# Layer-normed residual chain of attention, gated and recurrent mixers for 32 sequences

A Trainium2 kernel in raw Bass, and a series of changes to it. Each change is traced through the code, then its result is given.

A prologue block folds weights and pooled tokens into per-sequence keys, biases and values, and turns the weights through PSUM. The main block then runs 16 turns; each turn carries two sequences in two slots, each with its own arena of SBUF scratch and four of the eight PSUM banks. The sync engine loads inputs and stores `Y`, the tensor engine does transposes and matmuls, the scalar and vector engines empty PSUM, and GpSimd adds biases and takes powers. Counting semaphores that only grow order the engines: `once` and `nth` wait for a turn's base count plus a position within the turn, and `link` orders dependent instructions of one engine.

## The inputs

The reference program's inputs, by name, type and shape:

~~~text
x: float32 [32, 256, 256]
ctx_1024: float32 [32, 256, 256]
mask_BxS2_bf1: bool [32, 256]
L0_attn_Wq: float32 [256, 1024]
L0_attn_bq: float32 [1024]
L0_attn_Wk: float32 [256, 1024]
L0_attn_bk: float32 [1024]
L0_attn_Wv: float32 [256, 1024]
L0_attn_bv: float32 [1024]
L0_attn_Wo: float32 [1024, 256]
L0_attn_bo: float32 [256]
L0_xattn_igate_w: float32 [8, 768]
L0_xattn_igate_b: float32 [8]
L0_xattn_fgate_w: float32 [8, 768]
L0_xattn_fgate_b: float32 [8]
L0_xattn_out_w: float32 [256]
L0_ffn_w_gate: float32 [1024, 256]
L0_ffn_w_up: float32 [1024, 256]
L0_ffn_w_down: float32 [256, 1024]
L1_attn_norm_w: float32 [256]
L1_attn_norm_b: float32 [256]
L1_attn_in_w: float32 [256, 1024]
L1_attn_in_b: float32 [1024]
L1_attn_conv_w: float32 [512, 4]
L1_attn_conv_b: float32 [512]
L1_attn_bc_w: float32 [512, 32]
L1_attn_bc_b: float32 [32]
L1_attn_dtr_w: float32 [512, 16]
L1_attn_dtr_b: float32 [16]
L1_attn_dt_w: float32 [16, 512]
L1_attn_dt_b: float32 [512]
L1_attn_out_w: float32 [512, 256]
L1_attn_out_b: float32 [256]
L1_xattn_Wq: float32 [256, 256]
L1_xattn_bq: float32 [256]
L1_xattn_Wkv: float32 [256, 512]
L1_xattn_bkv: float32 [512]
L1_xattn_Wp: float32 [256, 256]
L1_xattn_bp: float32 [256]
L1_ffn_weight: float32 [256, 256]
~~~

## The kernel

This version passes the check below. Parts that the changes do not touch are left out, as marked.

~~~python
from contextlib import ExitStack
import numpy as np
import concourse.bass as bass
from concourse import mybir
B, S, D = 32, 256, 256
P = 128
TB, KC = S // P, D // P
SLOTS = 2
TURNS = B // SLOTS
AH, AD = 16, 64
POOL = 4
INNER = AH * AD
IC = INNER // P
HC = AH * POOL
MH, MD = 8, 32
FI = 1024
FC = FI // P
CH, CB = 512, 4
NS = 16
TAPS = 4
XH, XD = 16, 16
QB = 4
EPS = 1e-5
MAGIC = 1.5 * 2.0 ** 23
NEG = -1e30
LNS = 7
K_DVE = 190
# ... lines 28 to 51 left out
def build(nc, a, out):
    f32, bf16 = mybir.dt.float32, mybir.dt.bfloat16
    ALU, ACT, AX = mybir.AluOpType, mybir.ActivationFunctionType, mybir.AxisListType
    MUL, ADD, SUB, MAX, MIN = ALU.mult, ALU.add, ALU.subtract, ALU.max, ALU.min
    V, T, G, A = nc.vector, nc.tensor, nc.gpsimd, nc.scalar
    keys_d = nc.dram_tensor("keys_d", (B, P, KC * HC), f32, kind="Internal").ap()
    kbias_d = nc.dram_tensor("kbias_d", (B, HC), f32, kind="Internal").ap()
    vals_d = nc.dram_tensor("vals_d", (B, AH, POOL, D), f32, kind="Internal").ap()
    ctx = ExitStack()
    with ctx:
        ctx.enter_context(nc.allow_non_contiguous_dma(reason="small vectors of the prologue"))
        def sb(name, shape, dt=f32):
            return ctx.enter_context(nc.sbuf_tensor(name, shape, dt))
        def sem(name):
            return ctx.enter_context(nc.semaphore(name))
        PS = ctx.enter_context(nc.psum_tensor("PS", [P, 8, 512], f32))
# ... lines 68 to 136 left out
        with ExitStack() as early:
            def tmp(name, shape, dt=f32):
                return early.enter_context(nc.sbuf_tensor(name, shape, dt))
            XG = 4
            NX = B // XG
# ... lines 142 to 169 left out
            def _(g):
                for t in (bcdW, wq4, wk4, qb4, kb4, gw, bcdb):
                    G.memset(t[:], 0.0)
                for t in (onesm, onesrow, ones8):
                    G.memset(t[:], 1.0)
                G.memset(chmean[:], 1.0 / CH)
                G.memset(mhalf[:], -0.5).then_inc(tiles_set, 1)
                for k in range(NX):
                    if k >= 2:
                        g.wait_ge(pooled, k - 1)
                    g.dma_start(xall[:, k % 2], a_tok[:, XG * k:XG * (k + 1)]).then_inc(x_loaded[k % 2], 16)
            @block.sync
            def _(sp):
                sp.wait_ge(tiles_set, 1)
                def load(dst, src):
                    loads[0] += 1
                    sp.dma_start(dst, src).then_inc(w_loaded, 16)
                def row(name, lo=0, n=D):
                    return a[name][lo:lo + n].rearrange("(a n) -> a n", a=1).broadcast_to([P, n])
                def col(name):
                    return a[name].rearrange("(p a) -> p a", a=1)
# ... lines 191 to 241 left out
                for b in range(B):
                    sp.dma_start(vals_d[b].rearrange("h c n -> c h n"),
                                 valsT[POOL * b:POOL * (b + 1), :, :]).then_inc(folded_stored, 16)
                sp.wait_ge(folded_stored, 16 * (2 + B))
            @block.tensor
            def _(pe):
                pe.wait_ge(w_loaded, 16 * loads[0])
                for k in range(NX):
                    pe.wait_ge(x_loaded[k % 2], 16 * (k // 2 + 1))
                    for b in range(XG):
                        col = POOL * (XG * k + b)
                        for kc in range(KC):
                            for tb in range(TB):
                                last = T.matmul(PS[:, 0, kc * P + col:kc * P + col + POOL],
                                                xall[:, k % 2, b, tb, kc * P:(kc + 1) * P], poolm[:, tb, :],
                                                start=(tb == 0), stop=(tb == TB - 1))
                    last.then_inc(pooled, 1)
                for q in range(4):
                    for u in range(2):
                        for kc in range(KC):
                            j = 2 * q + u
                            last = T.transpose(PS[:, 1 + q, (u * 2 + kc) * P:(u * 2 + kc + 1) * P],
                                               Wq[:, kc, j * P:(j + 1) * P], ident[:])
                    last.then_inc(wq_turned, 1)
                pe.wait_ge(sum_kept, 1)
                pe.wait_ge(wq_kept, 4)
                for m in range(4):
                    W = (Wk, Wva)[m // 2]
                    for u in range(4):
                        j = 4 * (m % 2) + u
                        for kc in range(KC):
                            last = T.matmul(PS[:, 1 + m, u * P:(u + 1) * P], W[:, kc, j * P:(j + 1) * P],
                                            sumT[:, kc, :], start=(kc == 0), stop=(kc == KC - 1))
                    last.then_inc(kv_made, 1)
                pe.wait_ge(kv_kept, 4)
                for r in range(IC):
                    if r >= 2:
                        pe.wait_ge(keys_kept, r - 1)
                    for u in range(2):
                        rows = slice(AD * u, AD * (u + 1))
                        for kc in range(KC):
                            last = T.matmul(PS[:, 1 + 2 * (r % 2) + u, kc * P:(kc + 1) * P],
                                            WqT[rows, r, kc * P:(kc + 1) * P], kT[rows, r, :],
                                            start=True, stop=True)
                    last.then_inc(keys_made, 1)
                pe.wait_ge(keys_kept, IC)
                for r in range(4):
                    if r >= 2:
                        pe.wait_ge(kbias_kept, r - 1)
                    for u in range(4):
                        h = 4 * r + u
                        rows = slice(AD * (h % 2), AD * (h % 2) + AD)
                        last = T.matmul(PS[0:1, 1 + 2 * (r % 2) + u % 2, (u // 2) * P:(u // 2 + 1) * P], bqT[rows, h // 2:h // 2 + 1],
                                        kT[rows, h // 2, :], start=True, stop=True)
                    last.then_inc(kbias_made, 1)
                pe.wait_ge(kbias_kept, 4)
                for r in range(IC):
                    if r >= 2:
                        pe.wait_ge(vals_kept, r - 1)
                    for u in range(2):
                        rows = slice(AD * u, AD * (u + 1))
                        last = T.matmul(PS[:, 1 + 2 * (r % 2) + u, 0:D], vT[rows, r, :], Wo[rows, r, :],
                                        start=True, stop=True)
                    last.then_inc(vals_made, 1)
                for c in range(3 * KC):
                    last = T.transpose(PS[:, 5, c * 64:(c + 1) * 64], gw[:, c * P:(c + 1) * P], ident[0:64, 0:64])
                last.then_inc(gates_turned, 1)
                pe.wait_ge(sign_made, 1)
                for oc in range(2):
                    for kc in range(KC):
                        last = T.transpose(PS[:, 6, kc * D + oc * P:kc * D + (oc + 1) * P],
                                           sg1[:, oc, kc * P:(kc + 1) * P], ident[:])
                last.then_inc(sign_turned, 1)
                pe.wait_ge(vals_kept, IC)
                for n in range(3):
# ... lines 317 to 320 left out
                    for half in range(2):
                        if n:
                            pe.wait_ge(tern_kept, 2 * n - 1 + half)
                        at = 2048 * (1 + half)
                        for q in range(FC):
                            if n < 2:
                                src = wtb[:, q * D + half * P:q * D + (half + 1) * P]
                            else:
                                src = wtb[:, half * FI + q * P:half * FI + (q + 1) * P]
                            last = T.transpose(banks16[:, at + q * P:at + (q + 1) * P], src, identb[:])
                        last.then_inc(tern_turned, 1)
            @block.scalar
            def _(act):
                act.wait_ge(w_loaded, 16 * loads[0])
                for q in range(4):
                    act.wait_ge(wq_turned, q + 1)
                    A.activation(WqT[:, 2 * q:2 * q + 2, :],
                                 PS[:, 1 + q, :].rearrange("p (u n) -> p u n", u=2), ACT.Copy).then_inc(wq_kept, 1)
                for m in range(4):
                    act.wait_ge(kv_made, m + 1)
                    dst, bias = ((kT, bkT), (vT, bvT))[m // 2]
                    for u in range(4):
                        j = 4 * (m % 2) + u
                        last = A.activation(dst[:, j, :], PS[:, 1 + m, u * P:(u + 1) * P], ACT.Identity,
                                            bias=bias[:, j:j + 1])
                    last.then_inc(kv_kept, 1)
                for r in range(IC):
                    act.wait_ge(keys_made, r + 1)
                    for u in range(2):
                        for kc in range(KC):
                            last = A.activation(keysS[:, :, kc, 2 * r + u, :],
                                                PS[:, 1 + 2 * (r % 2) + u, kc * P:(kc + 1) * P]
                                                .rearrange("p (b c) -> p b c", c=POOL),
                                                ACT.Copy)
                    last.then_inc(keys_kept, 1)
                for r in range(4):
                    act.wait_ge(kbias_made, r + 1)
                    for u in range(4):
                        last = A.activation(kbS[:, :, 4 * r + u, :],
                                            PS[0:1, 1 + 2 * (r % 2) + u % 2, (u // 2) * P:(u // 2 + 1) * P]
                                            .rearrange("p (b c) -> p b c", c=POOL), ACT.Copy)
                    last.then_inc(kbias_kept, 1)
                for r in range(IC):
                    act.wait_ge(vals_made, r + 1)
                    at = 1 + 2 * (r % 2)
                    A.activation(valsT[:, 2 * r:2 * r + 2, :], PS[:, at:at + 2, 0:D], ACT.Copy).then_inc(vals_kept, 1)
                for n in range(3):
                    for half in range(2):
                        act.wait_ge(tern_turned, 2 * n + half + 1)
                        at = 2048 * (1 + half)
                        src = banks16[:, at:at + FI]
                        if n < 2:
                            last = A.activation((wgT, wuT)[n][:, half, :], src, ACT.Copy)
                        else:
                            last = A.activation(wdT[:, :, half * P:(half + 1) * P],
                                                src.rearrange("p (q n) -> p q n", q=FC), ACT.Copy)
                        last.then_inc(tern_kept, 1)
            @block.vector
            def _(dve):
                count = [0]
                def link(ins):
                    count[0] += 1
                    ins.then_inc(pro_dve, 1)
                    dve.wait_ge(pro_dve, count[0])
                dve.wait_ge(tiles_set, 1)
                dve.wait_ge(w_loaded, 16 * loads[0])
                dve.wait_ge(pooled, NX)
                V.tensor_copy(sumT[:], PS[:, 0, 0:KC * P].rearrange("p (k n) -> p k n", k=KC)).then_inc(sum_kept, 1)
                V.tensor_copy(identb[:], ident[:])
                link(V.tensor_scalar(sg1[:], sgr[:], 0.0, -1.0, ALU.is_lt, MUL))
                V.scalar_tensor_tensor(sg1[:], sgr[:], 0.0, sg1[:], ALU.is_gt, ADD).then_inc(sign_made, 1)
                V.tensor_tensor(kb4[:], kb4[:], krow[:].broadcast_to([P, QB]), ADD)
                V.tensor_tensor(qb4[:], qb4[:], qrow[:].broadcast_to([P, QB]), ADD)
                V.tensor_scalar(cw[:], cw[:], 0.5, None, MUL)
                V.tensor_scalar(cb[:], cb[:], 0.5, None, MUL)
                dve.wait_ge(gates_turned, 1)
                gps = PS[:, 5, 0:3 * KC * 64].rearrange("p (s k n) -> p s k n", s=3, k=KC)
                V.tensor_copy(gxT[:], gps[:, 0])
                link(V.tensor_copy(gcT[:], gps[:, 1]))
                V.tensor_tensor(gcT[:], gcT[:], gps[:, 2], ADD)
                dve.wait_ge(sign_turned, 1)
                V.tensor_copy(sgT[:], PS[:, 6, :].rearrange("p (k n) -> p k n", k=KC))
                dve.wait_ge(kv_made, 4)
                for n in range(3):
                    dve.wait_ge(raw_loaded, 16 * (n + 1))
                    V.tensor_reduce(wsum[:, n:n + 1], wraw[:], axis=AX.X, op=ADD,
                                    apply_absolute_value=True).then_inc(mean_summed, 1)
                    dve.wait_ge(mean_summed_all, n + 1)
                    link(V.tensor_scalar(wsc[:, n:n + 1], PS[:, 7, 0:1], 1.0 / (FI * D), 1e-5, MUL, MAX))
                    link(V.reciprocal(wsum[:, 3:4], wsc[:, n:n + 1]))
                    V.tensor_scalar(wt1, wraw[:], wsum[:, 3:4], 0.5, MUL, ALU.is_gt)
                    link(V.tensor_scalar(wraw[:], wraw[:], wsum[:, 3:4], -0.5, MUL, ALU.is_lt))
                    if n:
                        dve.wait_ge(tern_turned, 2 * n)
                    V.tensor_tensor(wtb[:], wt1, wraw[:], SUB).then_inc(tern_made, 1)
                    dve.wait_ge(tern_made, n + 1)
        def pair(name, shape, dt=f32):
            return [sb(f"{name}{s}", shape, dt) for s in range(SLOTS)]
# ... lines 419 to 427 left out
        X = pair("X", [P, TB, D])
        XB = pair("XB", [P, TB, D])
        R = pair("R", [P, TB, D])
# ... lines 431 to 434 left out
        arena = [sb(f"arena{s}", [P, 12 * 1024]) for s in range(SLOTS)]
        def carve(s, at, *dims):
            n = int(np.prod(dims))
            flat = arena[s][:, at:at + n]
            if len(dims) == 1:
                return flat
            names = " ".join("abcd"[:len(dims)])
            return flat.rearrange(f"p ({names}) -> p {names}", **dict(zip("abcd", dims)))
        SC = [carve(s, 0, TB, AH, POOL) for s in range(SLOTS)]
        AM = [carve(s, 128, TB, AH) for s in range(SLOTS)]
        AT = [carve(s, 256, S) for s in range(SLOTS)]
        FX = [carve(s, 0, S) for s in range(SLOTS)]
        FA = [carve(s, 256, S) for s in range(SLOTS)]
        LF = [carve(s, 512, S) for s in range(SLOTS)]
        CS = [carve(s, 768, S) for s in range(SLOTS)]
        GM = [carve(s, 1024, 2, S) for s in range(SLOTS)]
        RM = [carve(s, 1536, S) for s in range(SLOTS)]
        GT = [carve(s, 1792, 2, TB, MH) for s in range(SLOTS)]
        EM = [carve(s, 1824, TB, MH) for s in range(SLOTS)]
        NR = [carve(s, 1840, TB, MH) for s in range(SLOTS)]
        HM = [carve(s, 1856, TB * MH) for s in range(SLOTS)]
        HV = [carve(s, 1872, TB * MH) for s in range(SLOTS)]
        VA = [carve(s, 1888, TB, MH, MD + 1) for s in range(SLOTS)]
        HH = [carve(s, 2416, TB, MH, MD) for s in range(SLOTS)]
        HQ = [carve(s, 2928, TB, MH, MD) for s in range(SLOTS)]
        DC = [carve(s, 3440, MH, 384) for s in range(SLOTS)]
        CC = [carve(s, 6512, MH, 384) for s in range(SLOTS)]
        QF = [carve(s, 0, TB, D) for s in range(SLOTS)]
        QB16 = [carve(s, 512, 256).bitcast(bf16).rearrange("p (t n) -> p t n", t=TB) for s in range(SLOTS)]
        QT16 = [carve(s, 768, 256).bitcast(bf16).rearrange("p (k n) -> p k n", k=KC) for s in range(SLOTS)]
        TH = [carve(s, 1024, FI) for s in range(SLOTS)]
# ... lines 466 to 468 left out
        PADDED = S + TAPS - 1
        XP = [carve(s, 0, CB, PADDED) for s in range(SLOTS)]
        XC = [carve(s, 1040, CB, S) for s in range(SLOTS)]
        XA = [carve(s, 2064, CB, S) for s in range(SLOTS)]
        ZG = [carve(s, 3088, CB, S) for s in range(SLOTS)]
        DT = [carve(s, 4112, CB, S) for s in range(SLOTS)]
        BCR = [carve(s, 5136, S) for s in range(SLOTS)]
        AB = [[carve(s, 5392 + 1024 * k, CB, S) for k in range(2)] for s in range(SLOTS)]
        BX = [carve(s, 7440, CB, S) for s in range(SLOTS)]
        HS = [carve(s, 8464, CB, S) for s in range(SLOTS)]
        YC = [[carve(s, 9488 + 1024 * k, CB, S) for k in range(2)] for s in range(SLOTS)]
        Q4 = [carve(s, 0, QB, S) for s in range(SLOTS)]
        K4 = [carve(s, 1024, QB, S) for s in range(SLOTS)]
        VX = [carve(s, 2048, TB, XH, XD + 1) for s in range(SLOTS)]
        MX = [carve(s, 2592, TB, XH) for s in range(SLOTS)]
        MT = [carve(s, 2624, S) for s in range(SLOTS)]
        PT = [[carve(s, 2880 + 512 * k, TB, S) for k in range(2)] for s in range(SLOTS)]
        OR = [carve(s, 3904, TB, XH) for s in range(SLOTS)]
        AO = [carve(s, 3936, TB, XH, XD) for s in range(SLOTS)]
        def bank(s, k, n=1):
            return PS[:, 4 * s + k, :] if n == 1 else PS[:, 4 * s + k:4 * s + k + n, :].rearrange("p b n -> p (b n)")
        def sems(*names):
            return [sem(n) for n in names]
        x_in = [sem(f"x_in{s}") for s in range(SLOTS)]
        c_in = [sem(f"c_in{s}") for s in range(SLOTS)]
        y_out = [sem(f"y_out{s}") for s in range(SLOTS)]
        (x_turned, x_kept, c_turned, c_kept, sc_made, sc_less_max, sc_exp, att_made, att_turned, att_kept,
         att_out, att_res) = sems("x_turned", "x_kept", "c_turned", "c_kept", "sc_made", "sc_less_max", "sc_exp",
# ... lines 497 to 515 left out
         xp_made, xp_res) = sems(
            "x4_ready", "x4_turned", "x4_kept", "q4_made", "k4_made", "q4_kept", "k4_kept", "v_made", "vx_made",
            "mneg_made", "s_made", "mx_made", "mx_turned", "mt_kept", "mt_placed", "q4_full", "st_made", "pt_made",
            "xo_made", "ao_made", "ao_turned", "ao_kept", "xproj_made", "xproj_res")
        x5_ready, x5_turned, x5_kept, y_made, y_ready = sems("x5_ready", "x5_turned", "x5_kept", "y_made", "y_ready")
        pads_set = sem("pads_set")
        passed = sem("passed")
        x3_ready = sem("x3_ready")
        dve_chain, act_chain, pool_chain = sem("dve_chain"), sem("act_chain"), sem("pool_chain")
        Y = pair("Y", [P, TB, D])
        PAIR = range(SLOTS)
        def once(eng, what, i, s):
            eng.wait_ge(what, i * SLOTS + (s + 1))
        def nth(eng, what, i, per_turn, n):
            eng.wait_ge(what, i * per_turn + n)
        def settled(eng):
            eng.sem_inc(passed, 1)
        block = ctx.enter_context(nc.Block())
        x_seq = a["x"].rearrange("b (t p) d -> b p t d", p=P)
        c_seq = a["ctx_1024"].rearrange("b (t p) d -> b p t d", p=P)
        y_seq = out.rearrange("b (t p) d -> b p t d", p=P)
        XLOADS, CLOADS = 4 * 16, 2 * 16
        @block.sync
        def _(sp):
            def load_x(s, b):
                sp.dma_start(xin[s][:], x_seq[b]).then_inc(x_in[s], 16)
                sp.dma_start(keys[s][:], keys_d[b].rearrange("p (k n) -> p k n", k=KC)).then_inc(x_in[s], 16)
                sp.dma_start(kbias[s][:], kbias_d[b].rearrange("(a n) -> a n", a=1)).then_inc(x_in[s], 16)
                sp.dma_start(vals[s][:], vals_d[b].rearrange("h c n -> (h c) n")).then_inc(x_in[s], 16)
            def load_c(s, b):
                sp.dma_start(cin[s][:], c_seq[b]).then_inc(c_in[s], 16)
                sp.dma_start(mrow[s][:], a["mask"][b].rearrange("(a n) -> a n", a=1)).then_inc(c_in[s], 16)
            def store(s, b, i):
                once(sp, y_ready, i, s)
                settled(sp)
                sp.dma_start(y_seq[b], Y[s][:]).then_inc(y_out[s], 16)
            for s in PAIR:
                load_x(s, s)
                load_c(s, s)
            with sp.Fori(0, TURNS - 1) as i:
                for s in PAIR:
                    once(sp, att_out, i, s)
                    settled(sp)
                    nth(sp, x_added, i, 3 * SLOTS, s + 1)
                    settled(sp)
                    load_x(s, i * SLOTS + (SLOTS + s))
                for s in PAIR:
                    once(sp, c_turned, i, s)
                    once(sp, va_made, i, s)
                    once(sp, mneg_made, i, s)
                    settled(sp)
                    load_c(s, i * SLOTS + (SLOTS + s))
                for s in PAIR:
                    store(s, i * SLOTS + s, i)
            for s in PAIR:
                store(s, B - SLOTS + s, TURNS - 1)
            for s in PAIR:
                sp.wait_ge(y_out[s], 16 * TURNS)
        @block.gpsimd
        def _(g):
            with g.Fori(0, TURNS) as i:
                def pow_half(s, k):
                    nth(g, ln_var, i, LNS * SLOTS, SLOTS * k + s + 1)
                    G.tensor_tensor(rstd[s][:], rstd[s][:], mhalf[:, 0:TB], ALU.pow).then_inc(ln_rstd, 1)
                def add_bias(s, src, bias):
                    for tb in range(TB):
                        last = G.tensor_tensor(XB[s][:, tb, :], src[s][:, tb, :], bias[:], ADD)
                    last.then_inc(x_added, 1)
                for s in PAIR:
                    g.wait_ge(x_in[s], i * XLOADS + XLOADS)
                    add_bias(s, xin, bo_b)
                for s in PAIR:
                    g.wait_ge(c_in[s], i * CLOADS + CLOADS)
                    settled(g)
                    G.memset(VA[s][:, :, :, MD:MD + 1], 1.0)
                    for tb in range(TB):
                        last = G.tensor_copy(VA[s][:, tb, :, 0:MD], cin[s][:, tb, :].rearrange("p (h d) -> p h d", d=MD))
                    last.then_inc(va_made, 1)
                for s in PAIR:
                    pow_half(s, 0)
                for s in PAIR:
                    nth(g, decay_made, i, 4 * SLOTS, 4 * (s + 1))
                    settled(g)
                    for at in (0, 256):
                        last = G.affine_select(out=DC[s][:, :, at:at + P], in_=DC[s][:, :, at:at + P],
                                               compare_op=ALU.is_ge, fill=0.0, base=0,
                                               pattern=[[0, MH], [1, P]], channel_multiplier=-1)
                    last.then_inc(decay_masked, 1)
                for s in PAIR:
                    once(g, hv_made, i, s)
                    G.tensor_tensor(HV[s], HV[s], mhalf[:], ALU.pow).then_inc(hr_made, 1)
                for s in PAIR:
                    pow_half(s, 1)
                for s in PAIR:
                    pow_half(s, 2)
                for s in PAIR:
                    G.memset(XP[s][:, :, 0:TAPS - 1], 0.0)
                    for k in range(2):
                        last = G.memset(AB[s][k][:, :, 0:1], 0.0)
                    last.then_inc(pads_set, 1)
                for s in PAIR:
                    once(g, x3_ready, i, s)
                    add_bias(s, X, ob_b)
                for s in PAIR:
                    pow_half(s, 3)
                for s in PAIR:
                    pow_half(s, 4)
                for s in PAIR:
                    once(g, x4_ready, i, s)
                    add_bias(s, X, bp_b)
                for s in PAIR:
                    pow_half(s, 5)
                for s in PAIR:
                    pow_half(s, 6)
        @block.scalar
        def _(act):
            K_ACT = 2 * SLOTS
            with act.Fori(0, TURNS) as i:
                count = [0]
                def link(ins):
                    count[0] += 1
                    ins.then_inc(act_chain, 1)
                    act.wait_ge(act_chain, i * K_ACT + count[0])
                def keep(dst, ps, made, kept, s, n=1):
                    once(act, made, i, s)
                    A.activation(dst, ps, ACT.Copy).then_inc(kept, 1)
                def turned(s, k=0):
                    return bank(s, k).rearrange("p (k n) -> p k n", k=KC)
# ... lines 644 to 758 left out
        def _(pe):
            with pe.Fori(0, TURNS) as i:
                def turn(s, src, made, k=0):
                    for kc in range(KC):
                        for tb in range(TB):
                            last = T.transpose(bank(s, k)[:, kc * S + tb * P:kc * S + (tb + 1) * P],
                                               src[:, tb, kc * P:(kc + 1) * P], ident[:])
                    last.then_inc(made, 1)
                def product(dst, lhs, rhs, n):
                    for k in range(n):
                        last = T.matmul(dst, lhs(k), rhs(k), start=(k == 0), stop=(k == n - 1))
                    return last
                def toks(tb):
                    return slice(tb * P, (tb + 1) * P)
                for s in PAIR:
                    pe.wait_ge(x_in[s], i * XLOADS + XLOADS)
# ... lines 775 to 777 left out
                for s in PAIR:
                    once(pe, x_kept, i, s)
                    for tb in range(TB):
                        dst = bank(s, 1)[:, tb * HC:(tb + 1) * HC]
                        for kc in range(KC):
                            T.matmul(dst, xT[s][:, kc, toks(tb)], keys[s][:, kc, :], start=(kc == 0), stop=False)
                        last = T.matmul(dst, onesrow[:], kbias[s][:], start=False, stop=True)
                    last.then_inc(sc_made, 1)
                for s in PAIR:
                    once(pe, att_made, i, s)
                    settled(pe)
                    for tb in range(TB):
                        last = T.transpose(bank(s, 2)[0:HC, toks(tb)], SC[s][:, tb].rearrange("p h c -> p (h c)"), ident[:])
                    last.then_inc(att_turned, 1)
                for s in PAIR:
                    once(pe, att_kept, i, s)
                    for tb in range(TB):
                        last = T.matmul(bank(s, 3)[:, tb * D:(tb + 1) * D], AT[s][0:HC, toks(tb)], vals[s][:],
                                        start=True, stop=True)
                    last.then_inc(att_out, 1)
# ... lines 798 to 805 left out
                        T.matmul(dst, gxT[:, kc, :], xT[s][:, kc, :], start=(kc == 0), stop=False)
                    for kc in range(KC):
                        last = T.matmul(dst, gcT[:, kc, :], cT[s][:, kc, :], start=False, stop=(kc == KC - 1))
                    last.then_inc(gates_made, 1)
                for s in PAIR:
                    once(pe, gm_made, i, s)
                    settled(pe)
                    for g2 in range(2):
                        for tb in range(TB):
                            at = 256 + (2 * g2 + tb) * MH
                            last = T.transpose(bank(s, 1)[:, at:at + MH], GM[s][0:MH, g2, toks(tb)], ident[0:MH, 0:MH])
                    last.then_inc(gm_turned, 1)
                for s in PAIR:
# ... lines 819 to 825 left out
                for s in PAIR:
                    once(pe, em_made, i, s)
                    def scores(h):
                        rows, kc = slice(MD * (h % 4), MD * (h % 4) + MD), h // 4
                        if h >= 2:
                            nth(pe, cc_made, i, MH * SLOTS, MH * s + h - 1)
                        T.matmul(bank(s, h % 2)[:, 0:S], cT[s][rows, kc, 0:P], xT[s][rows, kc, :], start=True, stop=True)
                        T.matmul(bank(s, h % 2)[:, S:S + P], cT[s][rows, kc, P:S], xT[s][rows, kc, P:S],
                                 start=True, stop=True).then_inc(qk_made, 1)
                    scores(0)
# ... lines 836 to 838 left out
                    for h in range(MH):
                        nth(pe, cc_made, i, MH * SLOTS, MH * s + h + 1)
                        at = slice(h * (MD + 1), (h + 1) * (MD + 1))
                        T.matmul(bank(s, 2)[:, at], CC[s][:, h, 0:P], VA[s][:, 0, h, :], start=True, stop=True)
                        T.matmul(bank(s, 3)[:, at], CC[s][:, h, P:S], VA[s][:, 0, h, :], start=True, stop=False)
                        last = T.matmul(bank(s, 3)[:, at], CC[s][:, h, S:S + P], VA[s][:, 1, h, :], start=False, stop=True)
# ... lines 845 to 907 left out
                    def cast(n):
                        dst = bank(s, 2 + n % 2)
                        T.matmul(dst[:, 0:S], sel[:, n, :], BCR[s][0:32], start=True, stop=True)
                        T.matmul(dst[:, S:], sel[:, NS + n, :], BCR[s][0:32], start=True, stop=True).then_inc(bc_cast, 1)
# ... lines 912 to 922 left out
                for s in PAIR:
                    once(pe, g_made, i, s)
                    for tb in range(TB):
                        last = product(bank(s, 2)[:, tb * D:(tb + 1) * D], lambda c: XA[s][:, c, toks(tb)],
                                       lambda c: moW[:, c, :], CB)
                    last.then_inc(mo_made, 1)
# ... lines 929 to 931 left out
                for s in PAIR:
                    once(pe, x4_kept, i, s)
                    for q in range(QB):
                        last = product(bank(s, 2, 2)[:, q * S:(q + 1) * S], lambda k: wq4[:, k, q, :],
                                       lambda k: xT[s][:, k, :], KC)
                    last.then_inc(q4_made, 1)
                    once(pe, mneg_made, i, s)
                    for q in range(QB):
                        dst = bank(s, 0, 2)[:, q * S:(q + 1) * S]
                        for kc in range(KC):
# ... lines 942 to 944 left out
                for s in PAIR:
                    once(pe, q4_kept, i, s)
                    for sb_ in range(TB):
                        last = product(bank(s, 2)[:, sb_ * D:(sb_ + 1) * D], lambda k: cT[s][:, k, toks(sb_)],
                                       lambda k: Wv[:, k, :], KC)
                    last.then_inc(v_made, 1)
                for s in PAIR:
                    once(pe, k4_kept, i, s)
                    once(pe, vx_made, i, s)
                    for r in range(TB * QB):
                        tb, j = divmod(r, QB)
                        if r >= 2:
                            nth(pe, mx_made, i, TB * QB * SLOTS, TB * QB * s + r - 1)
                        rows = slice(32 * j, 32 * j + 32)
                        for q in range(QB):
                            last = T.matmul(bank(s, 2 * (r % 2), 2)[:, q * S:(q + 1) * S], Q4[s][rows, q, toks(tb)],
                                            K4[s][rows, q, :], start=True, stop=True)
                        last.then_inc(s_made, 1)
                for s in PAIR:
                    nth(pe, mx_made, i, TB * QB * SLOTS, TB * QB * (s + 1))
                    settled(pe)
                    for tb in range(TB):
                        last = T.transpose(bank(s, 0)[0:XH, toks(tb)], MX[s][:, tb, :], ident[:])
                    last.then_inc(mx_turned, 1)
                for s in PAIR:
                    once(pe, mt_kept, i, s)
                    for q in range(QB):
                        last = T.matmul(bank(s, 2, 2)[:, q * S:(q + 1) * S], maxrow[:, q, :], MT[s][0:XH],
                                        start=True, stop=True)
                    last.then_inc(mt_placed, 1)
                for s in PAIR:
                    once(pe, q4_full, i, s)
                    def shifted(h):
                        rows = slice(32 * (h % 4), 32 * (h % 4) + 32)
                        if h >= 2:
                            nth(pe, pt_made, i, XH * SLOTS, XH * s + h - 1)
                        for sb_ in range(TB):
                            last = T.matmul(bank(s, h % 2)[:, sb_ * S:(sb_ + 1) * S], K4[s][rows, h // 4, toks(sb_)],
                                            Q4[s][rows, h // 4, :], start=True, stop=True)
                        last.then_inc(st_made, 1)
                    shifted(0)
                    shifted(1)
                    for h in range(XH):
                        nth(pe, pt_made, i, XH * SLOTS, XH * s + h + 1)
                        for tb in range(TB):
                            last = product(bank(s, 2 + tb)[:, h * (XD + 1):(h + 1) * (XD + 1)],
                                           lambda k: PT[s][h % 2][:, k, toks(tb)], lambda k: VX[s][:, k, h, :], TB)
                        last.then_inc(xo_made, 1)
                        if h + 2 < XH:
# ... lines 994 to 997 left out
                for s in PAIR:
                    once(pe, ao_kept, i, s)
                    for tb in range(TB):
                        last = product(bank(s, 1)[:, tb * D:(tb + 1) * D], lambda k: xT[s][:, k, toks(tb)],
                                       lambda k: Wp[:, k, :], KC)
                    last.then_inc(xp_made, 1)
# ... lines 1004 to 1006 left out
                for s in PAIR:
                    once(pe, x5_kept, i, s)
                    for tb in range(TB):
                        last = product(bank(s, 3)[:, tb * D:(tb + 1) * D], lambda k: xT[s][:, k, toks(tb)],
                                       lambda k: sgT[:, k, :], KC)
                    last.then_inc(y_made, 1)
        @block.vector
        def _(dve):
            with dve.Fori(0, TURNS) as i:
                count = [0]
                def link(ins):
                    count[0] += 1
                    ins.then_inc(dve_chain, 1)
                    dve.wait_ge(dve_chain, i * K_DVE + count[0])
                def ln_stats(s, src):
                    for tb in range(TB):
                        last = V.bn_stats(stats[s][:, tb, :], src[:, tb, :])
                    link(last)
                    settled(dve)
                    for tb in range(TB):
                        last = V.bn_aggr(mv[s][:, tb, :], stats[s][:, tb, :])
                    link(last)
                    V.tensor_scalar(rstd[s][:], mv[s][:, :, 1], EPS, None, ADD).then_inc(ln_var, 1)
                def ln_apply(s, src, dst, k, ready=None):
                    nth(dve, ln_rstd, i, LNS * SLOTS, SLOTS * k + s + 1)
                    for tb in range(TB):
                        last = V.tensor_scalar(dst[:, tb, :], src[:, tb, :], mv[s][:, tb, 0:1], rstd[s][:, tb:tb + 1],
                                               SUB, MUL)
                    if ready is None:
                        link(last)
                    else:
                        last.then_inc(ready, 1)
                        once(dve, ready, i, s)
                def residual(s, ps, base, k):
                    link(V.tensor_tensor(R[s][:], ps.rearrange("p (t n) -> p t n", t=TB), base[s][:], ADD))
                    ln_stats(s, R[s])
                for s in PAIR:
                    once(dve, sc_made, i, s)
                    link(V.scalar_tensor_tensor(SC[s].rearrange("p t h c -> p (t h c)"), bank(s, 1)[:, 0:TB * HC],
                                                AD ** -0.5, amask[:], MUL, ADD))
                    link(V.tensor_reduce(AM[s], SC[s], axis=AX.X, op=MAX))
                    V.tensor_tensor(SC[s].rearrange("p t h c -> p (t h) c"), SC[s].rearrange("p t h c -> p (t h) c"),
                                    AM[s].rearrange("p t h -> p (t h)").unsqueeze(2).broadcast_to([P, TB * AH, POOL]),
                                    SUB).then_inc(sc_less_max, 1)
                for s in PAIR:
                    once(dve, sc_exp, i, s)
                    link(V.tensor_reduce(AM[s], SC[s], axis=AX.X, op=ADD))
                    link(V.reciprocal(AM[s], AM[s]))
                    V.tensor_tensor(SC[s].rearrange("p t h c -> p (t h) c"), SC[s].rearrange("p t h c -> p (t h) c"),
# ... lines 1056 to 1192 left out
                for s in PAIR:
                    nth(dve, dt_soft, i, 2 * SLOTS, 2 * (s + 1))
                    V.tensor_scalar(DT[s], DT[s], 0.001, 0.1, MAX, MIN).then_inc(dt_made, 1)
                for s in PAIR:
                    once(dve, dtm_made, i, s)
# ... lines 1198 to 1229 left out
                        last = V.tensor_tensor(VX[s][:, sb_, :, 0:XD],
                                               bank(s, 2)[:, sb_ * D:(sb_ + 1) * D].rearrange("p (h d) -> p h d", d=XD),
                                               bv_b[:].rearrange("p (h d) -> p h d", d=XD), ADD)
                    last.then_inc(vx_made, 1)
                for s in PAIR:
                    for r in range(TB * QB):
                        tb, j = divmod(r, QB)
                        nth(dve, s_made, i, TB * QB * SLOTS, TB * QB * s + r + 1)
                        V.tensor_reduce(MX[s][:, tb].rearrange("p (q j) -> p j q", j=4)[:, j],
                                        bank(s, 2 * (r % 2), 2).rearrange("p (q n) -> p q n", q=QB), axis=AX.X, op=MAX,
                                        negate=True).then_inc(mx_made, 1)
                for s in PAIR:
                    once(dve, mt_placed, i, s)
                    V.tensor_tensor(Q4[s].rearrange("p q n -> p (q n)"), bank(s, 2, 2),
                                    Q4[s].rearrange("p q n -> p (q n)"), ADD).then_inc(q4_full, 1)
                for s in PAIR:
                    nth(dve, xo_made, i, XH * SLOTS, XH * (s + 1))
                    ps = PS[:, 4 * s + 2:4 * s + 4, 0:XH * (XD + 1)].rearrange("p t (h d) -> p t h d", h=XH)
                    link(V.reciprocal(OR[s], ps[:, :, :, XD]))
                    for tb in range(TB):
# ... lines 1250 to 1256 left out
                for s in PAIR:
                    ln_apply(s, R[s], X[s], 5, x5_ready)
                for s in PAIR:
                    once(dve, y_made, i, s)
                    residual(s, bank(s, 3), X, 6)
                for s in PAIR:
                    dve.wait_ge(y_out[s], i * 16)
                    ln_apply(s, R[s], Y[s], 6, y_ready)
                assert count[0] == K_DVE, count[0]
_INS = {"x": "x", "ctx_1024": "ctx_1024", "mask_BxS2_bf1": "mask"}
def kernel(**inputs):
    import concourse.bacc as _bacc
    from concourse.bass_utils import run_bass_kernel_spmd as _run
    nc = _bacc.Bacc("TRN2", target_bir_lowering=False, num_devices=1)
    arrays, args = {}, {}
    for name, v in {**inputs, **constants()}.items():
# ... lines 1273 to 1276 left out
        args[_INS.get(name, name)] = nc.dram_tensor(f"in_{name}", v.shape, mybir.dt.from_np(v.dtype),
                                                    kind="ExternalInput").ap()
    out = nc.dram_tensor("out_dram", (B, S, D), mybir.dt.float32, kind="ExternalOutput").ap()
# ... lines 1280 to 1283 left out
~~~

## The check

Each version is built for the chip and then run in the instruction-level simulator with its race detector on. The run must end, and the outputs must be finite and agree with the reference within bounds. A version can fail by a data race (a PSUM bank conflict among them), a semaphore race, a deadlock, NaN or inf, wrong values, a read of memory that it has not written, or a refusal by the build. The simulator fills memory that was never written with NaN and refuses most reads of bytes that still belong to an earlier tile.

## Change 1, to the kernel above

This one passes the check and is taken as given; some later changes start from it.

~~~diff
--- before.py
+++ after.py
@@ -519,7 +519,6 @@
             "xo_made", "ao_made", "ao_turned", "ao_kept", "xproj_made", "xproj_res")
         x5_ready, x5_turned, x5_kept, y_made, y_ready = sems("x5_ready", "x5_turned", "x5_kept", "y_made", "y_ready")
         pads_set = sem("pads_set")
-        passed = sem("passed")
         x3_ready = sem("x3_ready")
         dve_chain, act_chain, pool_chain = sem("dve_chain"), sem("act_chain"), sem("pool_chain")
         Y = pair("Y", [P, TB, D])
@@ -528,8 +527,6 @@
             eng.wait_ge(what, i * SLOTS + (s + 1))
         def nth(eng, what, i, per_turn, n):
             eng.wait_ge(what, i * per_turn + n)
-        def settled(eng):
-            eng.sem_inc(passed, 1)
         block = ctx.enter_context(nc.Block())
         x_seq = a["x"].rearrange("b (t p) d -> b p t d", p=P)
         c_seq = a["ctx_1024"].rearrange("b (t p) d -> b p t d", p=P)
@@ -547,7 +544,6 @@
                 sp.dma_start(mrow[s][:], a["mask"][b].rearrange("(a n) -> a n", a=1)).then_inc(c_in[s], 16)
             def store(s, b, i):
                 once(sp, y_ready, i, s)
-                settled(sp)
                 sp.dma_start(y_seq[b], Y[s][:]).then_inc(y_out[s], 16)
             for s in PAIR:
                 load_x(s, s)
@@ -555,15 +551,12 @@
             with sp.Fori(0, TURNS - 1) as i:
                 for s in PAIR:
                     once(sp, att_out, i, s)
-                    settled(sp)
                     nth(sp, x_added, i, 3 * SLOTS, s + 1)
-                    settled(sp)
                     load_x(s, i * SLOTS + (SLOTS + s))
                 for s in PAIR:
                     once(sp, c_turned, i, s)
                     once(sp, va_made, i, s)
                     once(sp, mneg_made, i, s)
-                    settled(sp)
                     load_c(s, i * SLOTS + (SLOTS + s))
                 for s in PAIR:
                     store(s, i * SLOTS + s, i)
@@ -586,7 +579,6 @@
                     add_bias(s, xin, bo_b)
                 for s in PAIR:
                     g.wait_ge(c_in[s], i * CLOADS + CLOADS)
-                    settled(g)
                     G.memset(VA[s][:, :, :, MD:MD + 1], 1.0)
                     for tb in range(TB):
                         last = G.tensor_copy(VA[s][:, tb, :, 0:MD], cin[s][:, tb, :].rearrange("p (h d) -> p h d", d=MD))
@@ -595,7 +587,6 @@
                     pow_half(s, 0)
                 for s in PAIR:
                     nth(g, decay_made, i, 4 * SLOTS, 4 * (s + 1))
-                    settled(g)
                     for at in (0, 256):
                         last = G.affine_select(out=DC[s][:, :, at:at + P], in_=DC[s][:, :, at:at + P],
                                                compare_op=ALU.is_ge, fill=0.0, base=0,
@@ -785,7 +776,6 @@
                     last.then_inc(sc_made, 1)
                 for s in PAIR:
                     once(pe, att_made, i, s)
-                    settled(pe)
                     for tb in range(TB):
                         last = T.transpose(bank(s, 2)[0:HC, toks(tb)], SC[s][:, tb].rearrange("p h c -> p (h c)"), ident[:])
                     last.then_inc(att_turned, 1)
@@ -809,7 +799,6 @@
                     last.then_inc(gates_made, 1)
                 for s in PAIR:
                     once(pe, gm_made, i, s)
-                    settled(pe)
                     for g2 in range(2):
                         for tb in range(TB):
                             at = 256 + (2 * g2 + tb) * MH
@@ -962,7 +951,6 @@
                         last.then_inc(s_made, 1)
                 for s in PAIR:
                     nth(pe, mx_made, i, TB * QB * SLOTS, TB * QB * (s + 1))
-                    settled(pe)
                     for tb in range(TB):
                         last = T.transpose(bank(s, 0)[0:XH, toks(tb)], MX[s][:, tb, :], ident[:])
                     last.then_inc(mx_turned, 1)
@@ -1022,7 +1010,6 @@
                     for tb in range(TB):
                         last = V.bn_stats(stats[s][:, tb, :], src[:, tb, :])
                     link(last)
-                    settled(dve)
                     for tb in range(TB):
                         last = V.bn_aggr(mv[s][:, tb, :], stats[s][:, tb, :])
                     link(last)
~~~

## Change 2, to the kernel above

~~~diff
--- before.py
+++ after.py
@@ -550,6 +550,7 @@
                 settled(sp)
                 sp.dma_start(y_seq[b], Y[s][:]).then_inc(y_out[s], 16)
             for s in PAIR:
+                sp.sem_inc(y_out[s], 16)
                 load_x(s, s)
                 load_c(s, s)
             with sp.Fori(0, TURNS - 1) as i:
@@ -570,7 +571,7 @@
             for s in PAIR:
                 store(s, B - SLOTS + s, TURNS - 1)
             for s in PAIR:
-                sp.wait_ge(y_out[s], 16 * TURNS)
+                sp.wait_ge(y_out[s], 16 * (TURNS + 1))
         @block.gpsimd
         def _(g):
             with g.Fori(0, TURNS) as i:
@@ -1260,7 +1261,7 @@
                     once(dve, y_made, i, s)
                     residual(s, bank(s, 3), X, 6)
                 for s in PAIR:
-                    dve.wait_ge(y_out[s], i * 16)
+                    dve.wait_ge(y_out[s], i * 16 + 16)
                     ln_apply(s, R[s], Y[s], 6, y_ready)
                 assert count[0] == K_DVE, count[0]
 _INS = {"x": "x", "ctx_1024": "ctx_1024", "mask_BxS2_bf1": "mask"}
~~~

The change adds 16 to each `y_out[s]` before the first loads and raises the vector engine's wait and the sync engine's final wait on it by 16. Two things are to be checked: whether `y_out[s]` may take a `sp.sem_inc` as well as its stores' increments, and whether each raised wait is met only once the store it stands for has landed.

`y_out[s]` now has two sources. `sp.sem_inc(y_out[s], 16)` runs once per slot ahead of that slot's first loads, with no wait before it in the sync block, and each `store` adds 16. One sequencer issues both, the increment first. At most one store per slot is in flight, because the next needs `y_ready`, which follows the vector engine's wait for the store before it. The count is therefore a fixed 16 plus 16 for each landed store, and always settles on a multiple of 16. The guidance that a DMA's semaphore be dedicated and 0 at its first DMA is not met here, but the offset is a whole 16 and every printed wait on `y_out[s]` includes it.

In turn `i` the vector engine waits for `i * 16 + 16`. The offset gives 16 and the stores of turns 0 to `i - 1` give 16 each, so all `i` of them must have landed in full. Turn 0 needs 16, which the offset alone supplies, so nothing blocks there.

The loop makes 15 stores per slot and the line after it one more. The total is 16 + 256 = 272, and `16 * (TURNS + 1)` is 272, so the final wait needs every store.

Verdict: it passes the check.

Result: the version passed the check.

## Change 3, on top of change 1

~~~diff
--- before.py
+++ after.py
@@ -941,12 +941,12 @@
                     once(pe, k4_kept, i, s)
                     once(pe, vx_made, i, s)
                     for r in range(TB * QB):
-                        tb, j = divmod(r, QB)
+                        tb, q = divmod(r, QB)
                         if r >= 2:
                             nth(pe, mx_made, i, TB * QB * SLOTS, TB * QB * s + r - 1)
-                        rows = slice(32 * j, 32 * j + 32)
-                        for q in range(QB):
-                            last = T.matmul(bank(s, 2 * (r % 2), 2)[:, q * S:(q + 1) * S], Q4[s][rows, q, toks(tb)],
+                        for j in range(4):
+                            rows = slice(32 * j, 32 * j + 32)
+                            last = T.matmul(bank(s, j)[:, (r % 2) * S:(r % 2 + 1) * S], Q4[s][rows, q, toks(tb)],
                                             K4[s][rows, q, :], start=True, stop=True)
                         last.then_inc(s_made, 1)
                 for s in PAIR:
@@ -1220,10 +1220,10 @@
                     last.then_inc(vx_made, 1)
                 for s in PAIR:
                     for r in range(TB * QB):
-                        tb, j = divmod(r, QB)
+                        tb, q = divmod(r, QB)
                         nth(dve, s_made, i, TB * QB * SLOTS, TB * QB * s + r + 1)
-                        V.tensor_reduce(MX[s][:, tb].rearrange("p (q j) -> p j q", j=4)[:, j],
-                                        bank(s, 2 * (r % 2), 2).rearrange("p (q n) -> p q n", q=QB), axis=AX.X, op=MAX,
+                        V.tensor_reduce(MX[s][:, tb, 4 * q:4 * q + 4],
+                                        PS[:, 4 * s:4 * s + 4, (r % 2) * S:(r % 2 + 1) * S], axis=AX.X, op=MAX,
                                         negate=True).then_inc(mx_made, 1)
                 for s in PAIR:
                     once(dve, mt_placed, i, s)
~~~

The change makes each score round cover one `q` and four row groups `j`, one bank per `j`, with alternate rounds using alternate bank halves, and regroups the `MX` reduction to match. Two things are to be checked: whether the tensor engine may write one half of `bank(s, j)` while the vector engine reads the other, and whether column `4 * q + j` of `MX` receives that head's maximum.

In every round the loop over `j` writes all four banks of the slot, columns `(r % 2) * S` to `(r % 2 + 1) * S`. Reduction `r` reads the same half of those four banks after `s_made` has counted round `r`. The tensor engine waits only for `r >= 2`, on `mx_made` at `8s + r - 1`, which is the completion of reduction `r - 2`.

Round 1 therefore has no wait. When `s_made` releases reduction 0, the vector engine reads columns 0 to 255 of banks 0 to 3, while the round 1 matmul for `j = 0` writes columns 256 to 511 of bank 0. The Trainium skill's PSUM page forbids two engines in one 2 KiB bank on the same 32-partition quadrant, even at disjoint columns. Both use partitions 0 to 127 and nothing orders them: a data race.

The columns are right. `shifted` places head `h` at rows `32 * (h % 4)` and chunk `h // 4`, so the head is `4 * q + j`, and the banks are reduced in the order of `j` into `4 * q:4 * q + 4`.

Verdict: it fails with a data race.

Result: the version failed with a data race.

~~~text
PsumBankConflict: PSUM bank conflict (core 0): DVE READ(PS) and the earlier PE WRITE(PS) both use PSUM bank 0, partitions 0-31, and nothing orders them: the earlier instruction is PE instruction #830 and engine DVE is only synchronized with PE instructions through #829. Two engines may not access one 2048-byte PSUM bank within the same 32-partition quadrant at the same time, reads included and whether or not their bytes overlap (here partitions 0-127 on PE and 0-127 on DVE): the bank is one single-ported RAM per partition and the hardware does not arbitrate. On trn2 the NEFF runs to completion and NRT reports TRAINIUM_NC_ERROR_TYPE_PSUM_COLLISION (NRT_EXEC_COMPLETED_WITH_ERR, code 1004), a colliding read can return corrupted data and a colliding Activation or DVE write is mostly dropped; measured for every pairing of a PE write, an Activation read or write and a DVE read or write in one block, clean across quadrants and across banks. Order the two with a semaphore wait, or put them on different banks. (neuron-cc's scheduler fences such pairs, in a pass concourse does not run; Tile serializes the accesses to each PSUM bank.)
[cut]
~~~

## Change 4, on top of change 1

~~~diff
--- before.py
+++ after.py
@@ -348,9 +348,9 @@
                     act.wait_ge(keys_made, r + 1)
                     for u in range(2):
                         for kc in range(KC):
+                            at = (2 * u + kc) * P
                             last = A.activation(keysS[:, :, kc, 2 * r + u, :],
-                                                PS[:, 1 + 2 * (r % 2) + u, kc * P:(kc + 1) * P]
-                                                .rearrange("p (b c) -> p b c", c=POOL),
+                                                PS[:, 1 + r % 4, at:at + P].rearrange("p (b c) -> p b c", c=POOL),
                                                 ACT.Copy)
                     last.then_inc(keys_kept, 1)
                 for r in range(4):
~~~

The change makes the scalar engine's copies into `keysS` read round `r` from four adjacent column blocks of bank `1 + r % 4`. Two things are to be checked: whether the key matmuls of round `r` write those columns of that bank, and whether the `keys_made` and `keys_kept` counts keep the tensor engine from writing a bank that the scalar engine is still reading.

The matmuls still write `PS[:, 1 + 2 * (r % 2) + u, kc * P:(kc + 1) * P]`: round 0 columns 0 to 255 of banks 1 and 2, round 1 those of banks 3 and 4. The copies now take columns 0 to 511 of bank 1 in round 0 and of bank 2 in round 1. Columns 256 to 511 of bank 1 hold products of the `kv_made` stage, and bank 2 has nothing of round 1. `keysS` receives wrong products, a fault that shows only when outputs are compared after the run.

The counts break sooner. `keys_made` at 2 releases the copies of round 1, all four of which read bank 2. At `r = 2` the tensor engine waits for `keys_kept` at `r - 1 = 1`, the copies of round 0 only. Its `u = 0` matmuls go to bank 1, its `u = 1` matmuls to bank 2. Nothing orders these behind the scalar engine's reads of bank 2, and both sides use partitions 0 to 127. Two engines can be in one bank and quadrant at the same time: a data race.

Verdict: it fails with a data race.

Result: the version failed with a data race.

~~~text
PsumBankConflict: PSUM bank conflict (core 0): PE WRITE(PS) and the earlier Activation READ(PS) both use PSUM bank 2, partitions 0-31, and nothing orders them: the earlier instruction is Activation instruction #28 and engine PE is only synchronized with Activation instructions through #24. Two engines may not access one 2048-byte PSUM bank within the same 32-partition quadrant at the same time, reads included and whether or not their bytes overlap (here partitions 0-127 on Activation and 0-127 on PE): the bank is one single-ported RAM per partition and the hardware does not arbitrate. On trn2 the NEFF runs to completion and NRT reports TRAINIUM_NC_ERROR_TYPE_PSUM_COLLISION (NRT_EXEC_COMPLETED_WITH_ERR, code 1004), a colliding read can return corrupted data and a colliding Activation or DVE write is mostly dropped; measured for every pairing of a PE write, an Activation read or write and a DVE read or write in one block, clean across quadrants and across banks. Order the two with a semaphore wait, or put them on different banks. (neuron-cc's scheduler fences such pairs, in a pass concourse does not run; Tile serializes the accesses to each PSUM bank.)
[cut]
~~~

## Change 5, on top of change 2

~~~diff
--- before.py
+++ after.py
@@ -571,7 +571,7 @@
             for s in PAIR:
                 store(s, B - SLOTS + s, TURNS - 1)
             for s in PAIR:
-                sp.wait_ge(y_out[s], 16 * (TURNS + 1))
+                sp.wait_ge(y_out[s], 16 * TURNS)
         @block.gpsimd
         def _(g):
             with g.Fori(0, TURNS) as i:
~~~

The change lowers the sync engine's final wait on `y_out[s]` from `16 * (TURNS + 1)` to `16 * TURNS`, and keeps the initial increment of 16. Two things are to be checked: whether the vector engine's wait for `i * 16 + 16` still protects `Y[s]` from being overwritten during a store, and whether the final wait is met only after the last turn's store has landed.

In turn `i` the vector engine still waits for `i * 16 + 16`. The initial `sp.sem_inc(y_out[s], 16)` gives 16 and each store of turns 0 to `i - 1` gives 16, so all `i` stores must have landed before `ln_apply` writes `Y[s]`. No store is overtaken, and this place holds.

The final wait is now `16 * TURNS = 256`. A slot makes 16 stores, 15 in the loop and one after it, which with the offset ends at 272. The offset and the first 15 stores make 256. In turn 15 the vector engine itself waits for `15 * 16 + 16 = 256` before it writes `Y[s]` and raises `y_ready`, and `store` waits for `y_ready` before it issues the sixteenth DMA.

So 256 is reached before the last store of the slot is even issued, and the final wait lets SP through at once. The increments from 256 to 272 on `y_out[0]` and `y_out[1]` have no waiter. The program can end with the last two sequences still on their way to `out`: a semaphore race.

Verdict: it fails with a semaphore race.

Result: the version failed with a semaphore race.

~~~text
SemaphoreRace: The program ends on core 0 but no engine of the core is ordered after these semaphore increments. Wait for each on core 0 before the program ends (a plain Pool drain also waits for Pool's own DMAs):
  semaphore $131 y_out0: SP (I-824) (incremented it to 272)
  semaphore $132 y_out1: SP (I-827) (incremented it to 272)
~~~
